# A change to a kernel

A Trainium2 kernel in raw Bass. Each change is traced through the code before it is run; then its result is given, and at the end why.

## The inputs

From the reference program:

~~~python
kernel_name = 'mk_flamingo_gated_d2_seqx_r8_0cca89'
~~~

The reference program's inputs, by name, type and shape:

~~~text
x: float32 [2, 512, 128]
ctx_1024: float32 [2, 32, 128]
mask_Bx1xSxS2_bk1: bool [2, 1, 512, 32]
g_xattn: float32 [2]
g_ffn: float32 [2]
L0_xattn_Wq: float32 [128, 128]
L0_xattn_bq: float32 [128]
L0_xattn_Wk: float32 [128, 128]
L0_xattn_bk: float32 [128]
L0_xattn_Wv: float32 [128, 128]
L0_xattn_bv: float32 [128]
L0_xattn_Wo: float32 [128, 128]
L0_xattn_bo: float32 [128]
L0_ffn_gamma1: float32 [128]
L0_ffn_Wq: float32 [128, 128]
L0_ffn_bq: float32 [128]
L0_ffn_Wdown: float32 [128, 64]
L0_ffn_bdown: float32 [64]
L0_ffn_Wup: float32 [64, 256]
L0_ffn_bup: float32 [256]
L0_ffn_Wo: float32 [128, 128]
L0_ffn_bo: float32 [128]
L0_ffn_gamma2: float32 [128]
L0_ffn_Wg: float32 [128, 8]
L0_ffn_bg: float32 [8]
L0_ffn_We: float32 [8, 128, 128]
L1_xattn_Wq: float32 [128, 128]
L1_xattn_bq: float32 [128]
L1_xattn_Wk: float32 [128, 128]
L1_xattn_bk: float32 [128]
L1_xattn_Wv: float32 [128, 128]
L1_xattn_bv: float32 [128]
L1_xattn_Wo: float32 [128, 128]
L1_xattn_bo: float32 [128]
L1_ffn_Wr: float32 [128, 64]
L1_ffn_br: float32 [64]
L1_ffn_Wup: float32 [64, 128, 32]
L1_ffn_bup: float32 [64, 32]
L1_ffn_Wgate: float32 [64, 128, 32]
L1_ffn_bgate: float32 [64, 32]
L1_ffn_Wdown: float32 [64, 32, 128]
L1_ffn_bdown: float32 [64, 128]
~~~

## The kernel

This version passes the check below. Parts that the changes do not touch are left out, as marked.

~~~python
from contextlib import ExitStack
import concourse.bass as bass
from concourse import mybir
ALU = mybir.AluOpType
ACT = mybir.ActivationFunctionType
AX = mybir.AxisListType
F32 = mybir.dt.float32
F32R = mybir.dt.float32r
U8 = mybir.dt.uint8
def at_least(eng, sem, value):
    if value > 0:
        eng.wait_ge(sem, value)
class Steps:
    def __init__(self, eng, sem):
        self.eng, self.sem, self.n = eng, sem, 0
    def mark(self, ins):
        ins.then_inc(self.sem, 1)
        self.n += 1
        return self.n
    def wait(self, n=None):
        self.eng.wait_ge(self.sem, self.n if n is None else n)
def gated_layers(nc, a, out):
    B, S, D = a["x"].shape
    C = a["ctx_1024"].shape[1]
    HD = 8
    H = D // HD
    T = B * S
    P = 128
    NT = T // P
    TB = S // P
    L = a["L0_ffn_Wdown"].shape[1]
    E0 = a["L0_ffn_We"].shape[0]
    E1, _, EH = a["L1_ffn_Wup"].shape
    G = 64
    NG = T // G
    BUDGET = NG * 16
    NC = E1 * EH // P
    EC = P // EH
    CH = P // C
    HC = H // CH
    HC9 = HD + 1
    SC = float(HD) ** -0.5
    HALF = T // 2
    GH = HALF // G
    assert P == D and B == 2 and HALF == S == 512 and 2 * E1 == P and H * C == 512
    with ExitStack() as ctx:
        def sb(name, shape, dt=F32):
            return ctx.enter_context(nc.sbuf_tensor(name, shape, dt))
        def bank(name):
            return ctx.enter_context(nc.psum_tensor(name, [P, 512], F32))
        def sem(name):
            return ctx.enter_context(nc.semaphore(name))
        x = sb("x_tok", [P, NT, D])
        ctx_in = sb("ctx_in", [B * C, D])
        bcol = sb("bcol", [P, 4])
        gcol = sb("gcol", [P, 4])
        tg = sb("tg", [P, 4])
        brow = sb("brow", [P, 8 * D + E0 + E1])
        maskt = sb("maskt", [P, NT, C], U8)
        fq_in = sb("fq_in", [P, D])
        fdown_in = sb("fdown_in", [P, L])
        fup_in = sb("fup_in", [L, 2 * D])
        bup_row = sb("bup_row", [1, 2 * D])
        bdown_col = sb("bdown_col", [L, 1])
        gam = sb("gam", [P, 2])
        fo = sb("fo", [P, D])
        wg = sb("wg", [P, E0])
        we = sb("we", [P, E0, D])
        wr = sb("wr", [P, E1])
        wup = sb("wup", [P, E1, EH])
        wgate = sb("wgate", [P, E1, EH])
        wdn = sb("wdn", [P, NC, D])
        bdn = sb("bdn", [P, 2, D])
        bug_in = sb("bug_in", [2 * NC, P])
        bug = sb("bug", [P, 2, NC])
        ident = sb("ident", [P, P])
        row0 = sb("row0", [P, P])
        headmask = sb("headmask", [P, H])
        jmask = sb("jmask", [P, CH])
        eps = sb("eps", [P, 3])
        neg = sb("neg", [P, 1])
        ones = sb("ones", [P, 512])
        swap = sb("swap", [P, P])
        samehalf = sb("samehalf", [P, P])
        low2high = sb("low2high", [P, P])
        upto = sb("upto", [P, P])
        high = sb("high", [P, 1])
        sel = sb("sel", [P, 2, NC, P], F32R)
        halfcol = sb("halfcol", [P, 2])
        sel_mark = sb("sel_mark", [P, 2])
        def before(name, shape, dt=F32):
            with nc.sbuf_tensor(name, shape, dt) as tensor:
                return tensor
        products = before("products", [P, 2, 2, H * H * HD])
        ws = before("ws", [P, NC, 2, 2, P], F32R)
        hg_high = sb("hg_high", [P, NC // 2, T])
        assert 2 * 2 * H * H * HD == NC * 2 * 2 * P == NC // 2 * T
        hg_low = sb("hg_low", [P, NC // 2, T])
        early = hg_low[:, :, :].rearrange("p c t -> p (c t)")
        def hidden_values(c, b):
            return (hg_low, hg_high)[c // (NC // 2)][:, c % (NC // 2), b * HALF:(b + 1) * HALF]
        taken = [0]
        def shared(*dims):
            n = 1
            for d in dims:
                n *= d
            part = early[:, taken[0]:taken[0] + n]
            taken[0] += n
            assert taken[0] <= NC // 2 * T
            names = "abc"[:len(dims)]
            return part.rearrange(f"p ({' '.join(names)}) -> p {' '.join(names)}", **dict(zip(names, dims)))
# ... lines 112 to 119 left out
        wqkv = sb("wqkv", [P, 3 * D])
        bqs = sb("bqs", [P, 2])
        st6 = sb("st6", [P, TB, 6])
        mv = sb("mv", [P, 4 * NT, 2])
        lnv = sb("lnv", [P, 4 * NT])
        rstd = sb("rstd", [P, 4 * NT])
        lnu = sb("lnu", [P, NT])
        ustd = sb("ustd", [P, NT])
        negm, nmr, nmu = [sb(n, [P, NT]) for n in ("negm", "nmr", "nmu")]
        y = sb("y", [P, 2, D])
        yB = shared(NT, D)
        yT = sb("yT", [P, 2, P])
        yTD = sb("yTD", [P, T])
        qT = sb("qT", [P, 2, P])
        mx = sb("mx", [P, 2, H])
        e = shared(2, 512)
        eT = shared(2, 512)
        den = sb("den", [P, 2, H])
        rec = sb("rec", [P, 2, H])
        o = sb("o", [P, 2, D])
        oT = sb("oT", [P, 2, D])
        qkv = shared(4, 3 * D)
        prod, prov = products[:, 0], products[:, 1]
        sB = sb("sB", [P, 2, H * H])
        eB = sb("eB", [P, 2, H * H])
# ... lines 145 to 150 left out
        h2 = sb("h2", [P, 2, D])
        h2T = sb("h2T", [P, P])
        gmx = sb("gmx", [P, NT])
        gex = sb("gex", [P, 2, E0])
        gsum = sb("gsum", [P, NT])
        grec = sb("grec", [P, NT])
        rmx = sb("rmx", [P, NT])
        rex = sb("rex", [P, 2, E1])
        rsum = sb("rsum", [P, NT])
        rrec = sb("rrec", [P, NT])
        rsc = sb("rsc", [P, TB, 2, E1])
        rT = sb("rT", [P, HALF])
        sort = [sb(f"sort{i}", [P, HALF]) for i in (0, 1)]
        gs = sb("gs", [P, GH])
        gmin = sb("gmin", [P, GH])
        xh = before("xh", [P, T], F32R)
        allgs = sb("allgs", [P, 2 * HALF])
        xl = before("xl", [P, T], F32R)
        junk = sb("junk", [P, 2, 2 * HALF], mybir.dt.bfloat16)
        small = sb("small", [P, 16, GH])
        lmax = sb("lmax", [1, 4])
        st2 = sb("st2", [P, 8])
        gt = sb("gt", [P, HALF])
        other = gt
        cum = sb("cum", [P, HALF])
# ... lines 176 to 180 left out
        larger = gsb[:, :, :].rearrange("p a t -> p (a t)").bitcast(mybir.dt.bfloat16).rearrange("p (k t) -> p k t", k=3)
        fsr = sb("fsr", [P, 2, HALF], F32R)
        hgate = allgs[:, :].rearrange("p (e d) -> p e d", e=E0)
        hgateT = gsb[:, 0:2, :].rearrange("p a t -> p (a t)")
        rden = sb("rden", [P, 2, TB])
        scale3 = sb("scale3", [P, 2, TB])
        fT = sb("fT", [P, T])
        diag = fT[:, :].rearrange("p (c q) -> p c q", c=GH)
        res = allgs[:, :].rearrange("p (t d) -> p t d", t=NT)
        pTA, pTB, pS0, pS1, pE0, pE1, pO, pW = [bank(n) for n in ("pTA", "pTB", "pS0", "pS1", "pE0", "pE1", "pO", "pW")]
        pS, pE = (pS0, pS1), (pE0, pE1)
        BC = (pS0, pS1, pTA, pTB)
        ld_x = [sem("ld_x0"), sem("ld_x1")]
        ld_ctx = sem("ld_ctx")
        ld_w = [[sem(f"ld_w{l}k"), sem(f"ld_w{l}qvo")] for l in (0, 1)]
        ld_gate = sem("ld_gate")
        ld_b = [sem("ld_b0"), sem("ld_b1")]
        ld_rows = [sem(f"ld_rows{k}") for k in range(3)]
        ld_mask = sem("ld_mask")
        ld_ffn0 = sem("ld_ffn0")
        ld_ffn1 = sem("ld_ffn1")
        ld_up = sem("ld_up")
        ld_bug = sem("ld_bug")
        stored = sem("stored")
        rows_zero = sem("rows_zero")
# ... lines 206 to 282 left out
        hg_pool = sem("hg_pool")
        rT_low = sem("rT_low")
        compared = sem("compared")
        counted = sem("counted")
        mask_done = sem("mask_done")
        fs_whole = sem("fs_whole")
        pick_vec = sem("pick_vec")
        pick_ps = sem("pick_ps")
        allgs_done = sem("allgs_done")
        fs_done = sem("fs_done")
        bc_ps = sem("bc_ps")
        h_done = sem("h_done")
        down_ps = sem("down_ps")
        fT_done = sem("fT_done")
        res_ps = sem("res_ps")
        res_done = sem("res_done")
        BO0, BOF, BO1, BV0, BV1, BQKV = (i * D for i in range(6))
        BG = BQKV + 3 * D
        BR = BG + E0
        SCHEDULE = []
        for stage, first, last, beside in (("A", -4, NT + 1, 0), ("B", -4, NT + 2, 6), ("C", -4, NT + 1, 6), ("D", -3, NT, 6)):
            new = [(stage, i) for i in range(first, last + 1)]
            pairs = 4 if stage == "C" else beside
            old, SCHEDULE = SCHEDULE[len(SCHEDULE) - beside:], SCHEDULE[:len(SCHEDULE) - beside]
            SCHEDULE += [step for pair in zip(old, new[:pairs]) for step in pair] + old[pairs:] + new[pairs:]
        PIECES = 8
        def piece(k):
            which, first, n = k // (PIECES // 2), k % (PIECES // 2) * (2 * NC // PIECES), 2 * NC // PIECES
            src = (wup, wgate)[which][:, first * EC:(first + n) * EC, :].rearrange("p (c j) h -> p c (j h)", c=n)
            return src, ws[:, first:first + n, which, 0, :], ws[:, first:first + n, which, 1, :]
        PARTS = 6
        def ahead(l, t):
            return l == 1 and 0 <= t < 2
        HP = 12
        UNITS = [(c, b) for c in range(NC) for b in range(2)]
        COUNTED = (0, 1, 2, 3, 4)
        COUNTS = [(c, c in COUNTED) for c in (0, 1, 5, 2, 6, 3, 4, 7)]
        SORT = []
        k = 2
        while k <= HALF:
            SORT.append((k, None))
            j = k // 4
            while j >= 1:
                SORT.append((k, j))
                j //= 2
            k *= 2
        MERGE = [(HALF, HALF // 2), (HALF, HALF // 4), (HALF, HALF // 8)]
# ... lines 330 to 332 left out
        def _(sp):
            def col(name):
                return a[name].rearrange("(n a) -> n a", a=1)
            def row(name):
                return a[name].rearrange("(a n) -> a n", a=1)
            def attention_weight(l, i):
                sp.dma_start(w_in[l][:, i, :], a[f"L{l}_xattn_" + ("Wq", "Wk", "Wv", "Wo")[i]]).then_inc(
                    ld_w[l][int(i != 1)], 16)
            xr = a["x"].rearrange("b (t p) d -> p (b t) d", p=P)
            sp.dma_start(ctx_in[:, :], a["ctx_1024"].rearrange("b s d -> (b s) d")).then_inc(ld_ctx, 16)
            for i in (1, 0):
                attention_weight(0, i)
            sp.dma_start(x[:, 0:TB, :], xr[:, 0:TB, :]).then_inc(ld_x[0], 16)
            attention_weight(0, 2)
            attention_weight(0, 3)
            sp.dma_start(x[:, TB:NT, :], xr[:, TB:NT, :]).then_inc(ld_x[1], 16)
            for i in (1, 2, 0, 3):
                attention_weight(1, i)
            sp.dma_start(bcol[:, 2:3], col("L1_xattn_bq")).then_inc(ld_b[1], 16)
            sp.dma_start(bcol[:, 3:4], col("L1_xattn_bk")).then_inc(ld_b[1], 16)
            sp.wait_ge(rows_zero, 1)
            sp.dma_start(brow[0:1, BV1:BV1 + D], row("L1_xattn_bv")).then_inc(ld_rows[1], 16)
            sp.dma_start(fdown_in[:, :], a["L0_ffn_Wdown"]).then_inc(ld_ffn0, 16)
            sp.dma_start(fup_in[:, :], a["L0_ffn_Wup"]).then_inc(ld_ffn0, 16)
            sp.dma_start(bup_row[:, :], row("L0_ffn_bup")).then_inc(ld_ffn0, 16)
            sp.dma_start(bdown_col[:, :], col("L0_ffn_bdown")).then_inc(ld_ffn0, 16)
            for i in range(2):
                sp.dma_start(gam[:, i:i + 1], col(f"L0_ffn_gamma{i + 1}")).then_inc(ld_ffn0, 16)
            sp.dma_start(fq_in[:, :], a["L0_ffn_Wq"]).then_inc(ld_ffn0, 16)
            sp.dma_start(fo[:, :], a["L0_ffn_Wo"]).then_inc(ld_ffn0, 16)
            sp.dma_start(wg[:, :], a["L0_ffn_Wg"]).then_inc(ld_ffn0, 16)
            sp.dma_start(we[:, :, :], a["L0_ffn_We"].rearrange("e d f -> d e f")).then_inc(ld_ffn0, 16)
            for i, w in enumerate(("bup", "bgate")):
                sp.dma_start(bug_in[i * NC:(i + 1) * NC, :],
                             a["L1_ffn_" + w].rearrange("(c j) h -> c (j h)", j=EC)).then_inc(ld_bug, 16)
            for name, at, n in (("L0_ffn_bq", BQKV, D), ("L0_ffn_bo", BOF, D), ("L0_ffn_bg", BG, E0),
                                ("L1_xattn_bo", BO1, D), ("L1_ffn_br", BR, E1)):
                sp.dma_start(brow[0:1, at:at + n], row(name)).then_inc(ld_rows[2], 16)
            mr = a["mask_Bx1xSxS2_bk1"].rearrange("b o (t p) c -> p (b o t) c", p=P)
            sp.dma_start(maskt[:, :, :], mr).then_inc(ld_mask, 16)
            sp.dma_start(wr[:, :], a["L1_ffn_Wr"]).then_inc(ld_ffn1, 16)
            sp.dma_start(wup[:, :, :], a["L1_ffn_Wup"].rearrange("e d h -> d e h")).then_inc(ld_up, 16)
            sp.dma_start(wgate[:, :, :], a["L1_ffn_Wgate"].rearrange("e d h -> d e h")).then_inc(ld_up, 16)
            sp.dma_start(wdn[:, :, :], a["L1_ffn_Wdown"].rearrange("(c j) h d -> (j h) c d", j=EC)).then_inc(ld_up, 16)
            sp.wait_ge(bdn_zero, 2)
            for b in range(2):
                sp.dma_start(bdn[b * E1:(b + 1) * E1, b, :], a["L1_ffn_bdown"]).then_inc(ld_up, 16)
            orr = out.rearrange("b (t p) d -> p (b t) d", p=P)
            for b in range(2):
                sp.wait_ge(res_done, TB * (b + 1))
                sp.dma_start(orr[:, b * TB:(b + 1) * TB, :], res[:, b * TB:(b + 1) * TB, :]).then_inc(stored, 16)
            sp.wait_ge(stored, 32)
        @block.gpsimd
        def _(pool):
            steps = Steps(pool, pool_steps)
            def mask_from(tile, value, *selects):
                steps.mark(nc.gpsimd.memset(tile, value))
                for op, fill, base, pattern, mult in selects:
                    steps.wait()
                    steps.mark(nc.gpsimd.affine_select(out=tile, in_=tile, compare_op=op, fill=fill, base=base,
                                                       pattern=pattern, channel_multiplier=mult))
# ... lines 394 to 403 left out
            def block_keys(l):
                pool.wait_ge(kT_done[l], 1)
                for b in range(B):
                    nc.gpsimd.tensor_tensor(
                        kblk[l][:, b, :, :],
                        kT[l][:, b * C:(b + 1) * C].unsqueeze(1).to_broadcast([P, H, C]),
                        headmask[:, :].unsqueeze(2).to_broadcast([P, H, C]), ALU.mult).then_inc(kblk_done, 1)
# ... lines 411 to 430 left out
            def mul_qk(t):
                pool.wait_ge(qkv_done, t + 1)
                at_least(pool, redqk, t - 1)
                q = qkv[:, t % 4, 0:D].rearrange("p (h d) -> p h d", h=H)
                k = qkv[:, t % 4, D:2 * D].rearrange("p (h d) -> p h d", h=H)
                nc.gpsimd.tensor_tensor(prod[:, t % 2, :].rearrange("p (h g d) -> p h g d", h=H, g=H),
                                        q.unsqueeze(2).to_broadcast([P, H, H, HD]),
                                        k.unsqueeze(1).to_broadcast([P, H, H, HD]), ALU.mult).then_inc(mulqk, 1)
            def mul_av(t):
                pool.wait_ge(eB_done, t + 1)
                at_least(pool, redav, t - 1)
                w = eB[:, t % 2, :].rearrange("p (h g) -> p h g", h=H)
                v = qkv[:, t % 4, 2 * D:3 * D].rearrange("p (d g) -> p d g", d=HD)
                nc.gpsimd.tensor_tensor(prov[:, t % 2, :].rearrange("p (h d g) -> p h d g", h=H, d=HD)[:, 0:HP],
                                        w[:, 0:HP].unsqueeze(2).to_broadcast([P, HP, HD, H]),
                                        v.unsqueeze(1).to_broadcast([P, HP, HD, H]), ALU.mult).then_inc(mulav, 1)
            def weight_low(k):
                pool.wait_ge(w_high, k + 1)
                src, high, low = piece(k)
                nc.gpsimd.tensor_tensor(low, src, high.bitcast(F32), ALU.subtract).then_inc(w_low, 1)
            def normalise_c(t):
                n = 2 * NT + t
                pool.wait_ge(rstd_done, n + 1)
                pool.wait_ge(yT_ps, n - 1)
                nc.gpsimd.tensor_scalar(y[:, n % 2, :], x[:, t, :], mv[:, n, 0:1], rstd[:, n:n + 1],
                                        ALU.subtract, ALU.mult).then_inc(yC_done, 1)
            for t in range(NT + 1):
                if t < NT:
# ... lines 459 to 469 left out
            for t in range(NT):
                pool.wait_ge(x_high, t + 1)
                pool.wait_ge(yT_done, 3 * NT + t + 1)
                cols = slice(t * P, (t + 1) * P)
                nc.gpsimd.tensor_tensor(xl[:, cols], yTD[:, cols], xh[:, cols].bitcast(F32), ALU.subtract).then_inc(x_low, 1)
            pool.wait_ge(rT_done, 2)
            nc.gpsimd.tensor_tensor(fsr[:, 1, :], rT[:, :], fsr[:, 0, :].bitcast(F32), ALU.subtract).then_inc(rT_low, 1)
            for u, (c, b) in enumerate(UNITS):
                pool.wait_ge(gsb_done, u + 1)
                if u == 0:
                    pool.wait_ge(rT_ps, 1)
                nc.gpsimd.tensor_tensor(hidden_values(c, b), gsb[:, u % 3, :], silu[:, u % 4, :],
                                        ALU.mult).then_inc(hg_pool, 1)
            pool.wait_ge(hg_pool, len(UNITS))
            for b in range(2):
                at_least(pool, sel_done, b)
                mask_from(sel_f32.rearrange("p (c j h) -> p c j h", c=NC, j=EC), 0.0,
                          (ALU.not_equal, 1.0, -b * E1, [[-EC, NC], [-1, EC], [0, EH]], 1))
                steps.wait()
                nc.gpsimd.memset(sel_mark[:, b:b + 1], 0.0).then_inc(sel_made, 1)
            pool.wait_ge(mask_done, 1)
            nc.gpsimd.tensor_tensor(fs[:, :], gt[:, :], rT[:, :], ALU.mult).then_inc(fs_whole, 1)
        @block.scalar
        def _(act):
            steps = Steps(act, act_steps)
            def col(name):
                return a[name].rearrange("(n a) -> n a", a=1)
            for i, g in enumerate(("g_xattn", "g_ffn")):
                act.dma_start(gcol[:, 2 * i:2 * i + 2], a[g].partition_broadcast(P)).then_inc(ld_gate, 16)
            act.dma_start(bcol[:, 1:2], col("L0_xattn_bk")).then_inc(ld_b[0], 16)
            act.dma_start(bcol[:, 0:1], col("L0_xattn_bq")).then_inc(ld_b[0], 16)
            act.wait_ge(rows_zero, 1)
            for name, at in (("L0_xattn_bv", BV0), ("L0_xattn_bo", BO0)):
                act.dma_start(brow[0:1, at:at + D], a[name].rearrange("(a n) -> a n", a=1)).then_inc(ld_rows[0], 16)
            nc.scalar.preload_act_table_set("exp_and_others")
            act.wait_ge(ld_gate, 32)
            nc.scalar.activation(tg[:, :], gcol[:, :], ACT.Tanh).then_inc(tg_done, 1)
            nc.scalar.preload_act_table_set("natural_log_exp_and_others")
            def setup0():
                act.wait_ge(setup_ps, 3)
                nc.scalar.activation(wT[0][:, 0, :], pE[0][:, 0:D], ACT.Copy).then_inc(wT_done, 1)
                nc.scalar.activation(wT[0][:, 2:4, :].rearrange("p i n -> p (i n)"), pE[0][:, D:3 * D],
                                     ACT.Copy).then_inc(wT_done, 1)
                act.wait_ge(ld_b[0], 32)
                steps.mark(nc.scalar.mul(bqs[:, 0:1], bcol[:, 0:1], SC))
                steps.wait()
            def weights_ready(k):
                if k in (0, 1, 2, 4):
                    act.wait_ge(part_ps, k + 1)
                if k == 0:
                    nc.scalar.activation(wT[1][:, 0:3, :].rearrange("p i n -> p (i n)"), pTB[:, P:P + 3 * D],
                                         ACT.Copy).then_inc(part_read, 1)
                elif k == 1:
                    steps.mark(nc.scalar.activation(wT[1][:, 3, :], pTB[:, P:2 * P], ACT.Copy))
                    nc.scalar.activation(bug[:, :, :].rearrange("p i c -> p (i c)"), pTB[:, 2 * P:2 * P + 2 * NC],
                                         ACT.Copy).then_inc(part_read, 1)
                    act.wait_ge(ld_b[1], 32)
                    steps.mark(nc.scalar.mul(bqs[:, 1:2], bcol[:, 2:3], SC))
                elif k == 2:
                    nc.scalar.activation(kT[1][:, :], pTB[:, P:P + B * C], ACT.Identity, bias=bcol[:, 3:4]).then_inc(kT_done[1], 1)
                    nc.scalar.activation(wdT[:, :], pTB[0:L, 2 * P:2 * P + D], ACT.Copy).then_inc(part_read, 1)
                elif k == 4:
                    kv = pTB[:, P:P + 2 * D].rearrange("p (g k d) -> p k g d", g=H, k=2)
# ... lines 533 to 568 left out
            def copy_oT(n):
                act.wait_ge(oT_ps, n + 1)
                at_least(act, w_ps, n - 1)
                nc.scalar.activation(oT[:, n % 2, :], pTB[:, 0:P], ACT.Copy).then_inc(oT_done, 1)
            def exponentials(k):
                act.wait_ge(e_shift, k + 1)
                nc.scalar.activation(e[:, k % 2, :], e[:, k % 2, :], ACT.Exp).then_inc(e_done, 1)
# ... lines 576 to 606 left out
            def normalise(t):
                act.wait_ge(rstd_done, NT + t + 1)
                k = steps.mark(nc.scalar.activation(nmu[:, t:t + 1], ustd[:, t:t + 1], ACT.Copy, scale=negm[:, t:t + 1]))
                steps.wait(std_step[t])
                steps.mark(nc.scalar.activation(nmr[:, t:t + 1], rstd[:, NT + t:NT + t + 1], ACT.Copy, scale=negm[:, t:t + 1]))
                steps.wait(k)
                at_least(act, yT_ps, NT + t - 1)
                nc.scalar.activation(y[:, t % 2, :], x[:, t, :], ACT.Identity, bias=nmu[:, t:t + 1],
                                     scale=ustd[:, t:t + 1]).then_inc(yB_ready, 1)
                steps.wait(k + 1)
                nc.scalar.activation(yB[:, t, :], x[:, t, :], ACT.Identity, bias=nmr[:, t:t + 1],
                                     scale=rstd[:, NT + t:NT + t + 1]).then_inc(yB_done, 1)
            def heads(i):
# ... lines 620 to 634 left out
                if 0 <= t < NT:
# ... lines 636 to 642 left out
                    at_least(act, h2T_ps, t - 1)
                    nc.scalar.activation(h2[:, t % 2, :], xp[:, t % 2, :], ACT.Copy, scale=rms[:, t:t + 1]).then_inc(h2_done, 1)
                if 0 <= t < NT:
                    act.wait_ge(h2T_ps, t + 1)
                    at_least(act, gl_ps, t)
                    nc.scalar.activation(h2T[:, :], pTB[:, P:2 * P], ACT.Copy).then_inc(h2T_done, 1)
                if 0 <= i + 2 < NT:
                    act.wait_ge(proj_ps, NT + i + 2 + 1)
                    at_least(act, mulav, i - 1)
                    at_least(act, mulav_vec, i - 1)
                    nc.scalar.activation(qkv[:, (i + 2) % 4, :], pS[i % 2][:, 0:3 * D], ACT.Copy).then_inc(qkv_done, 1)
                if 0 <= i + 4 < NT:
                    normalise(i + 4)
# ... lines 656 to 669 left out
            def router(i):
                if 0 <= i + 2 < NT:
                    copy_yT(3 * NT + i + 2)
                if 0 <= i < NT:
                    act.wait_ge(rmx_done, i + 1)
                    at_least(act, rsc_done, i - 1)
                    nc.scalar.activation(rex[:, i % 2, :], pS[i % 2][:, 0:E1], ACT.Exp, bias=rmx[:, i:i + 1],
                                         accum_out=rsum[:, i:i + 1]).then_inc(rex_done, 1)
# ... lines 678 to 689 left out
            act.wait_ge(rT_ps, 1)
            nc.scalar.activation(rT[:, :], pTB[:, :], ACT.Copy).then_inc(rT_done, 1)
            nc.scalar.activation(fsr[:, 0, :], pTB[:, :], ACT.Copy).then_inc(rT_done, 1)
            for u, (c, b) in enumerate(UNITS):
                act.wait_ge(up_ps, u + 1)
                if u >= 4:
                    act.wait_ge(hg_pool, u - 3)
                nc.scalar.activation(silu[:, u % 4, :], pS[b][:, :], ACT.Silu, bias=bug[:, 0, c:c + 1]).then_inc(silu_done, 1)
                act.wait_ge(gate_ps, u + 1)
                at_least(act, hg_pool, u - 2)
                nc.scalar.activation(gsb[:, u % 3, :], pE[b][:, :], ACT.Identity, bias=bug[:, 1, c:c + 1]).then_inc(gsb_done, 1)
            act.wait_ge(pick_ps, 1)
            for b in range(2):
                nc.scalar.activation(allgs[:, b * HALF:(b + 1) * HALF], (pTA, pTB)[b][:, :], ACT.Copy).then_inc(allgs_done, 1)
            for k, c in enumerate(COUNTED):
                act.wait_ge(compared, k + 1)
                at_least(act, counted, k)
                nc.scalar.activation(junk[:, 1, :], larger[:, k % 3, :], ACT.Copy,
                                     accum_out=small[:, 0, c:c + 1]).then_inc(counted, 1)
            for b in range(2):
                act.wait_ge(sel_made, b + 1)
                nc.scalar.activation(sel[:, b, :, :].rearrange("p c q -> p (c q)"), sel_f32, ACT.Copy).then_inc(sel_done, 1)
            for b in range(2):
                act.wait_ge(down_ps, b + 1)
                nc.scalar.activation(fT[:, b * HALF:(b + 1) * HALF], pE[b][:, :], ACT.Copy).then_inc(fT_done, 1)
        @block.tensor
        def _(pe):
            mm = nc.tensor.matmul
            transpose = nc.tensor.transpose
            def bias(dst, row):
                return mm(dst, row0[:, :], row, start=False, stop=True)
            def values(l, b, dst):
                mm(dst, ctx4[:, b, :, :].rearrange("p j k -> p (j k)"), wT[l][:, 2, :], start=True, stop=False)
                at = (BV0, BV1)[l]
                return bias(dst, brow[:, at:at + D])
            pe.wait_ge(consts, 1)
            pe.wait_ge(ld_ctx, 16)
            transpose(pO[:, 0:B * C], ctx_in[:, :], ident[0:B * C, 0:B * C]).then_inc(setup_ps, 1)
            pe.wait_ge(ld_w[0][0], 16)
            transpose(pE1[:, 0:D], w_in[0][:, 1, :], ident[:, :]).then_inc(setup_ps, 1)
            pe.wait_ge(ctx_done, 2)
            pe.wait_ge(wk_done, 1)
# ... lines 732 to 734 left out
            m.then_inc(setup_ps, 1)
            mm(pTA[:, 0:B * C], wT[0][:, 1, :], ctxT[:, :]).then_inc(setup_ps, 1)
            pe.wait_ge(wT_done, 2)
            pe.wait_ge(ld_rows[0], 32)
# ... lines 739 to 764 left out
            def queries_before(n):
                return min(n, NT) + min(max(n - 2 * NT, 0), NT)
            def transpose_y(n):
# ... lines 768 to 771 left out
                else:
                    pe.wait_ge(y_done, (n if n < NT else n - 2 * NT) + 1)
                if n == 0:
                    pe.wait_ge(kT_done[0], 1)
                at_least(pe, yT_done, n)
                at_least(pe, x_high, n - 3 * NT)
                at_least(pe, q_done, queries_before(n))
                transpose(pTA[:, 0:P], y[:, n % 2, :], ident[:, :]).then_inc(yT_ps, 1)
            def transpose_o(n):
                pe.wait_ge(o_done, n + 1)
                at_least(pe, oT_done, n)
                at_least(pe, part_read, min(n + 1, PARTS))
                transpose(pTB[:, 0:P], o[:, n % 2, :], ident[:, :]).then_inc(oT_ps, 1)
            def project_o(n, w, bo):
                pe.wait_ge(oT_done, n + 1)
                at_least(pe, w_read, n)
                if NT < n < 2 * NT:
                    pe.wait_ge(gex_done, n - NT)
                elif n >= 2 * NT:
                    pe.wait_ge(gex_done, NT)
                mm(pW[:, 0:D], oT[:, n % 2, :], w, start=True, stop=False)
                bias(pW[:, 0:D], bo).then_inc(w_ps, 1)
            def scores_bank_free(n):
                if n < 2:
                    pe.wait_ge(vblk_done, 2)
                    return
                st, t = divmod(n - 2, NT)
                pe.wait_ge(*((e_shift, t + 1), (qkv_done, t + 1), (e_shift, NT + t + 1), (rex_done, t + 1))[st])
# ... lines 800 to 867 left out
                def experts(half):
                    t = i - 3
                    if 0 <= t < NT:
                        at_least(pe, moe_read, t)
                        if t == 0:
                            pe.wait_ge(o_done, NT)
                        pe.wait_ge(hgT_done, 2 * t + 1 + half)
                        for k in range(half * E0 // 2, (half + 1) * E0 // 2):
                            m = mm(pO[:, P:2 * P], hgateT[:, k * P:(k + 1) * P], we[:, k, :], start=k == 0, stop=k == E0 - 1)
                        if half == 1:
                            m.then_inc(moe_ps, 1)
# ... lines 879 to 893 left out
            def router(i):
                if 0 <= i + 2 < NT:
                    transpose_y(3 * NT + i + 2)
                t = i + 1
                if 0 <= t < NT:
                    n = 3 * NT + t
                    pe.wait_ge(yT_done, n + 1)
                    scores_bank_free(n)
                    mm(pS[n % 2][:, 0:E1], yTD[:, t * P:(t + 1) * P], wr[:, :], start=True, stop=False)
                    bias(pS[n % 2][:, 0:E1], brow[:, BR:BR + E1]).then_inc(proj_ps, 1)
            for stage, i in SCHEDULE:
                if (stage, i) == ("B", -2):
# ... lines 906 to 911 left out
            def transpose_scores():
                pe.wait_ge(rsc_done, NT)
                for j in range(TB):
                    m = transpose(pTB[:, j * P:(j + 1) * P], rsc[:, j, :, :].rearrange("p b e -> p (b e)"), ident[:, :])
                m.then_inc(rT_ps, 1)
            def split_product(dst, c, which, b):
                cols = slice(b * HALF, (b + 1) * HALF)
                high, low = ws[:, c, which, 0, :], ws[:, c, which, 1, :]
                mm(dst, high, xh[:, cols], start=True, stop=False)
                mm(dst, high, xl[:, cols], start=False, stop=False)
                return mm(dst, low, xh[:, cols], start=False, stop=True)
# ... lines 923 to 927 left out
            for u, (c, b) in enumerate(UNITS):
# ... lines 929 to 932 left out
                at_least(pe, gsb_done, u - 1)
                split_product(pE[b][:, :], c, 1, b).then_inc(gate_ps, 1)
            pe.wait_ge(pick_vec, 1)
            pe.wait_ge(rT_done, 2)
            dg = diag.rearrange("p c q -> p (c q)")
            for b in range(2):
                m = mm((pTA, pTB)[b][:, :], ones[:, 0:P], dg[:, b * HALF:(b + 1) * HALF])
            m.then_inc(pick_ps, 1)
            pe.wait_ge(pick_vec, 2)
            transpose(pO[0:1, 0:P], st2[:, 0:1], ident[:, :]).then_inc(pick_ps, 1)
            pe.wait_ge(pick_vec, 3)
            mm(pO[:, 256:257], ones[0:1, 0:P], lmax[0:1, 0:1]).then_inc(pick_ps, 1)
            pe.wait_ge(pick_vec, 4)
            tie, incl = small[:, 2, :], small[:, 3, :]
            mm(pW[:, 0:GH], upto[:, :], tie, start=True, stop=False)
            mm(pW[:, 0:GH], samehalf[:, :], incl, start=False, stop=False)
            mm(pW[:, 0:GH], low2high[:, :], incl[:, GH - 1:GH].to_broadcast([P, GH]), start=False, stop=True).then_inc(pick_ps, 1)
            pe.wait_ge(pick_vec, 5)
            mm(pO[:, 0:2], swap[:, :], st2[:, 2:4]).then_inc(pick_ps, 1)
            pe.wait_ge(pick_vec, 6)
            mm(pW[:, 0:2], swap[:, :], st2[:, 4:6]).then_inc(pick_ps, 1)
            pe.wait_ge(silu_done, len(UNITS))
            pe.wait_ge(hg_pool, len(UNITS))
            pe.wait_ge(sel_done, 2)
            pe.wait_ge(allgs_done, 2)
            def spread(u):
                c, b = UNITS[u]
                at_least(pe, h_done, u - 3)
                for part in range(2):
                    if u == 0:
                        pe.wait_ge(fs_done, part + 1)
                    m = mm(BC[u % 4][:, :], sel[:, b, c, :], fsr[:, part, :], start=part == 0, stop=part == 1)
                m.then_inc(bc_ps, 1)
            for u in range(2):
                spread(u)
            for u, (c, b) in enumerate(UNITS):
                if u + 2 < len(UNITS):
                    spread(u + 2)
                if u == 3:
                    pe.wait_ge(fs_whole, 1)
                    for j in range(TB):
                        m = mm(pO[:, 2 * j:2 * j + 2], fs[:, j * P:(j + 1) * P], halfcol[:, :])
                    m.then_inc(den_ps, 1)
                pe.wait_ge(h_done, u + 1)
                mm(pE[b][:, :], wdn[:, c, :], hidden_values(c, b), start=c == 0, stop=False)
                if c == NC - 1:
                    mm(pE[b][:, :], bdn[:, b, :], fs[:, :], start=False, stop=True).then_inc(down_ps, 1)
            pe.wait_ge(h_done, len(UNITS))
            for b in range(2):
                pe.wait_ge(fT_done, b + 1)
                for j in range(TB):
                    m = transpose((pTA, pTB)[b][:, j * P:(j + 1) * P],
                                  fT[:, b * HALF + j * P:b * HALF + (j + 1) * P], ident[:, :])
                m.then_inc(res_ps, 1)
        @block.vector
        def _(dve):
            v = nc.vector
            steps = Steps(dve, vec_steps)
            v.memset(brow[:, :], 0.0).then_inc(rows_zero, 1)
            for k, val in enumerate((1e-5, 1e-11, 1e-6)):
                v.memset(eps[:, k:k + 1], val).then_inc(eps_set, 1)
            v.memset(bdn[E1:P, 0, :], 0.0).then_inc(bdn_zero, 1)
            v.memset(bdn[0:E1, 1, :], 0.0).then_inc(bdn_zero, 1)
            def masked_values(l, b, src):
                vv = src.rearrange("p (c j d) -> p c j d", c=HC, j=CH)
                v.tensor_copy(vblk[l][:, b, :, :, HD], jmask[:, :].unsqueeze(1).to_broadcast([P, HC, CH]))
                v.tensor_tensor(vblk[l][:, b, :, :, 0:HD], vv,
                                jmask[:, :].unsqueeze(1).unsqueeze(3).to_broadcast([P, HC, CH, HD]),
                                ALU.mult).then_inc(vblk_done, 1)
            def setup0():
                dve.wait_ge(setup_ps, 1)
                v.tensor_copy(ctxT[:, :], pO[:, 0:B * C]).then_inc(ctx_done, 1)
                v.tensor_copy(ctx4[:, :, :, :], pO[:, 0:B * C].rearrange("p (b k) -> p b k", b=B).unsqueeze(2)
                              .to_broadcast([P, B, CH, C])).then_inc(ctx_done, 1)
                dve.wait_ge(setup_ps, 2)
                v.tensor_copy(wT[0][:, 1, :], pE[1][:, 0:D]).then_inc(wk_done, 1)
            def weights_ready(k):
                if k in (3, 5):
# ... lines 1011 to 1016 left out
                elif k == 5:
# ... lines 1018 to 1023 left out
                    v.tensor_tensor(brow[0:1, BQKV + 2 * D:BQKV + 3 * D].rearrange("p (d g) -> p g d", g=H),
                                    kvp[:, 1], kvb[:, 1], ALU.add).then_inc(part_read, 1)
            def statistics(*tiles):
                for n in tiles:
# ... lines 1028 to 1030 left out
                for k, n in enumerate(tiles):
# ... lines 1032 to 1036 left out
                    else:
                        v.bn_aggr(mv[:, n, :], st6[:, n % TB, :]).then_inc(stats, 1)
            def normalise(n):
                t = n % NT
                dve.wait_ge(rstd_done, n + 1)
                at_least(dve, yT_ps, n - 1)
                v.tensor_scalar(y[:, n % 2, :], x[:, t, :], mv[:, n, 0:1], rstd[:, n:n + 1],
                                ALU.subtract, ALU.mult).then_inc(y_done, 1)
            def shifted_scores(l, t):
                n, k = 2 * l * NT + t, l * NT + t
# ... lines 1047 to 1239 left out
            dve.wait_ge(allgs_done, 2)
            dve.wait_ge(hg_pool, len(UNITS))
            for c, adds in COUNTS:
                if adds:
# ... lines 1244 to 1246 left out
                else:
                    steps.mark(v.tensor_scalar(junk[:, 0, :], allgs[:, :], gs[:, c:c + 1], None, ALU.is_gt, ALU.add,
                                               accum_out=count[:, c:c + 1]))
                    steps.wait()
            dve.wait_ge(counted, len(COUNTED))
            steps.mark(v.scalar_tensor_tensor(out=cand, in0=count, scalar=float(BUDGET), in1=count,
                                              op0=ALU.is_lt, op1=ALU.mult))
            steps.wait()
            v.tensor_reduce(st2[:, 0:1], cand, AX.X, ALU.max).then_inc(pick_vec, 1)
            dve.wait_ge(pick_ps, 2)
            v.tensor_reduce(lmax[0:1, 0:1], pO[0:1, 0:P], AX.X, ALU.max).then_inc(pick_vec, 1)
            dve.wait_ge(pick_ps, 3)
            steps.mark(v.tensor_scalar(tie, count, pO[:, 256:257], None, ALU.is_equal))
            steps.wait()
            v.tensor_tensor_scan(incl, ones[:, 0:GH], tie, 0.0, ALU.mult, ALU.add).then_inc(pick_vec, 1)
            dve.wait_ge(pick_ps, 4)
            steps.mark(v.scalar_tensor_tensor(out=key, in0=pW[:, 0:GH], scalar=-1.0, in1=tie, op0=ALU.add, op1=ALU.mult))
# ... lines 1264 to 1271 left out
            steps.wait()
            v.tensor_reduce(st2[:, 2:3], gsel, AX.X, ALU.min).then_inc(pick_vec, 1)
            dve.wait_ge(pick_ps, 5)
            thr, room, need = st2[:, 6:7], st2[:, 7:8], st2[:, 1:2]
# ... lines 1276 to 1278 left out
            steps.mark(v.tensor_scalar(eq[:, :], rT[:, :], thr, None, ALU.is_equal, ALU.add, accum_out=st2[:, 5:6]))
            v.tensor_scalar(gt[:, :], rT[:, :], thr, None, ALU.is_gt, ALU.add, accum_out=st2[:, 4:5]).then_inc(pick_vec, 1)
            steps.wait()
            steps.mark(v.tensor_tensor_scan(cum[:, :], ones[:, :], eq[:, :], 0.0, ALU.mult, ALU.add))
            dve.wait_ge(pick_vec, 6)
            dve.wait_ge(pick_ps, 6)
            steps.mark(v.tensor_scalar(need, pW[:, 0:1], st2[:, 4:5], -1.0, ALU.add, ALU.mult))
# ... lines 1286 to 1289 left out
            steps.wait()
            steps.mark(v.tensor_tensor(need, need, room, ALU.subtract))
            steps.wait()
            steps.mark(v.scalar_tensor_tensor(out=eq[:, :], in0=cum[:, :], scalar=need, in1=eq[:, :],
                                              op0=ALU.is_le, op1=ALU.mult))
            steps.wait()
            v.tensor_tensor(gt[:, :], gt[:, :], eq[:, :], ALU.add).then_inc(mask_done, 1)
            dve.wait_ge(mask_done, 1)
            dve.wait_ge(rT_low, 1)
            for part in range(2):
                v.tensor_tensor(fsr[:, part, :], gt[:, :], fsr[:, part, :].bitcast(F32), ALU.mult).then_inc(fs_done, 1)
            dve.wait_ge(hg_pool, len(UNITS))
            for u, (c, b) in enumerate(UNITS):
                dve.wait_ge(bc_ps, u + 1)
                part = hidden_values(c, b)
                v.tensor_tensor(part, BC[u % 4][:, :], part, ALU.mult).then_inc(h_done, 1)
                if u == 6:
                    dve.wait_ge(den_ps, 1)
                    steps.mark(v.tensor_scalar(rden[:, :, :], pO[:, 0:2 * TB].rearrange("p (j b) -> p b j", b=2),
                                               1e-6, None, ALU.add))
                    steps.wait()
                    steps.mark(v.reciprocal(scale3[:, :, :], rden[:, :, :]))
                    steps.wait()
                    steps.mark(v.tensor_scalar(rden[:, :, :], scale3[:, :, :], tg[:, 3:4], None, ALU.mult))
            steps.wait()
            for b in range(2):
                dve.wait_ge(res_ps, b + 1)
                for j in range(TB):
                    t = b * TB + j
                    v.scalar_tensor_tensor(out=res[:, t, :], in0=(pTA, pTB)[b][:, j * P:(j + 1) * P],
                                           scalar=rden[:, b, j:j + 1], in1=x[:, t, :],
                                           op0=ALU.mult, op1=ALU.add).then_inc(res_done, 1)
def kernel(**inputs):
    import numpy as _np
    import concourse.bacc as _bacc
    from concourse import mybir as _mybir
    from concourse.bass_utils import run_bass_kernel_spmd as _run
    nc = _bacc.Bacc("TRN2", target_bir_lowering=False, num_devices=1)
    arrays, args = {}, {}
    for name, value in inputs.items():
        arr = _np.ascontiguousarray(value)
        arrays[f"in_{name}"] = arr
        args[name] = nc.dram_tensor(f"in_{name}", arr.shape, _mybir.dt.from_np(arr.dtype), kind="ExternalInput").ap()
    out = nc.dram_tensor("out_0", inputs["x"].shape, _mybir.dt.float32, kind="ExternalOutput").ap()
    gated_layers(nc, args, out)
    r = _run(nc, [arrays], core_ids=[0])
    return r.results[0]["out_0"]
~~~

## The check

Each version is built for the chip and then run in the instruction-level simulator with its race detector on. The run must end, and the outputs must be finite and agree with the reference within bounds. A version can fail by a data race, a semaphore race, a deadlock, NaN or inf, wrong values, a read of memory that it has not written, or a refusal by the build. The simulator fills memory that was never written with NaN and refuses most reads of bytes that still belong to an earlier tile.

## Change 1, to the kernel above

~~~diff
--- before.py
+++ after.py
@@ -50,12 +50,15 @@
             return ctx.enter_context(nc.psum_tensor(name, [P, 512], F32))
         def sem(name):
             return ctx.enter_context(nc.semaphore(name))
+        def before(name, shape, dt=F32):
+            with nc.sbuf_tensor(name, shape, dt) as tensor:
+                return tensor
         x = sb("x_tok", [P, NT, D])
         ctx_in = sb("ctx_in", [B * C, D])
         bcol = sb("bcol", [P, 4])
         gcol = sb("gcol", [P, 4])
         tg = sb("tg", [P, 4])
-        brow = sb("brow", [P, 8 * D + E0 + E1])
+        brow = before("brow", [P, 8 * D + E0 + E1])
         maskt = sb("maskt", [P, NT, C], U8)
         fq_in = sb("fq_in", [P, D])
         fdown_in = sb("fdown_in", [P, L])
@@ -65,10 +68,14 @@
         gam = sb("gam", [P, 2])
         fo = sb("fo", [P, D])
         wg = sb("wg", [P, E0])
-        we = sb("we", [P, E0, D])
+        wd_high0 = sb("wd_high0", [P, 8 * D + E0 + E1], F32R)
+        wd_high0 = wd_high0[:, 0:NC // 2 * D].rearrange("p (c d) -> p c d", d=D)
+        we = before("we", [P, E0, D])
+        wd_high1 = sb("wd_high1", [P, NC // 2, D], F32R)
         wr = sb("wr", [P, E1])
-        wup = sb("wup", [P, E1, EH])
-        wgate = sb("wgate", [P, E1, EH])
+        w_up_gate = before("w_up_gate", [P, 2, E1, EH])
+        wup, wgate = w_up_gate[:, 0], w_up_gate[:, 1]
+        hr = sb("hr", [P, 2, 4, HALF], F32R)
         wdn = sb("wdn", [P, NC, D])
         bdn = sb("bdn", [P, 2, D])
         bug_in = sb("bug_in", [2 * NC, P])
@@ -88,9 +95,6 @@
         sel = sb("sel", [P, 2, NC, P], F32R)
         halfcol = sb("halfcol", [P, 2])
         sel_mark = sb("sel_mark", [P, 2])
-        def before(name, shape, dt=F32):
-            with nc.sbuf_tensor(name, shape, dt) as tensor:
-                return tensor
         products = before("products", [P, 2, 2, H * H * HD])
         ws = before("ws", [P, NC, 2, 2, P], F32R)
         hg_high = sb("hg_high", [P, NC // 2, T])
@@ -129,7 +133,8 @@
         y = sb("y", [P, 2, D])
         yB = shared(NT, D)
         yT = sb("yT", [P, 2, P])
-        yTD = sb("yTD", [P, T])
+        yTD = before("yTD", [P, T])
+        wd_low0 = sb("wd_low0", [P, NC // 2, D], F32R)
         qT = sb("qT", [P, 2, P])
         mx = sb("mx", [P, 2, H])
         e = shared(2, 512)
@@ -160,7 +165,10 @@
         rrec = sb("rrec", [P, NT])
         rsc = sb("rsc", [P, TB, 2, E1])
         rT = sb("rT", [P, HALF])
-        sort = [sb(f"sort{i}", [P, HALF]) for i in (0, 1)]
+        sorts = before("sorts", [P, 2, HALF])
+        sort = [sorts[:, i, :] for i in (0, 1)]
+        wd_low1 = sb("wd_low1", [P, NC // 2, D], F32R)
+        wd = ((wd_high0, wd_high1), (wd_low0, wd_low1))
         gs = sb("gs", [P, GH])
         gmin = sb("gmin", [P, GH])
         xh = before("xh", [P, T], F32R)
@@ -190,6 +198,7 @@
         pTA, pTB, pS0, pS1, pE0, pE1, pO, pW = [bank(n) for n in ("pTA", "pTB", "pS0", "pS1", "pE0", "pE1", "pO", "pW")]
         pS, pE = (pS0, pS1), (pE0, pE1)
         BC = (pS0, pS1, pTA, pTB)
+        RESULT = (pO, pW)
         ld_x = [sem("ld_x0"), sem("ld_x1")]
         ld_ctx = sem("ld_ctx")
         ld_w = [[sem(f"ld_w{l}k"), sem(f"ld_w{l}qvo")] for l in (0, 1)]
@@ -292,6 +301,12 @@
         fs_done = sem("fs_done")
         bc_ps = sem("bc_ps")
         h_done = sem("h_done")
+        wdn_high = sem("wdn_high")
+        wdn_low = sem("wdn_low")
+        h_high = sem("h_high")
+        h_low_pool = sem("h_low_pool")
+        h_low_vec = sem("h_low_vec")
+        down_used = sem("down_used")
         down_ps = sem("down_ps")
         fT_done = sem("fT_done")
         res_ps = sem("res_ps")
@@ -314,6 +329,7 @@
         def ahead(l, t):
             return l == 1 and 0 <= t < 2
         HP = 12
+        TAIL = [(c, b) for b in range(2) for c in range(NC)]
         UNITS = [(c, b) for c in range(NC) for b in range(2)]
         COUNTED = (0, 1, 2, 3, 4)
         COUNTS = [(c, c in COUNTED) for c in (0, 1, 5, 2, 6, 3, 4, 7)]
@@ -487,8 +503,17 @@
                           (ALU.not_equal, 1.0, -b * E1, [[-EC, NC], [-1, EC], [0, EH]], 1))
                 steps.wait()
                 nc.gpsimd.memset(sel_mark[:, b:b + 1], 0.0).then_inc(sel_made, 1)
+            for k in range(2):
+                pool.wait_ge(wdn_high, k + 1)
+                nc.gpsimd.tensor_tensor(wd[1][k][:, :, :], wdn[:, k * NC // 2:(k + 1) * NC // 2, :],
+                                        wd[0][k][:, :, :].bitcast(F32), ALU.subtract).then_inc(wdn_low, 1)
             pool.wait_ge(mask_done, 1)
             nc.gpsimd.tensor_tensor(fs[:, :], gt[:, :], rT[:, :], ALU.mult).then_inc(fs_whole, 1)
+            for u in range(0, len(TAIL), 2):
+                c, b = TAIL[u]
+                pool.wait_ge(h_high, u + 1)
+                nc.gpsimd.tensor_tensor(hr[:, 1, u % 4, :], hidden_values(c, b), hr[:, 0, u % 4, :].bitcast(F32),
+                                        ALU.subtract).then_inc(h_low_pool, 1)
         @block.scalar
         def _(act):
             steps = Steps(act, act_steps)
@@ -706,12 +731,22 @@
                 at_least(act, counted, k)
                 nc.scalar.activation(junk[:, 1, :], larger[:, k % 3, :], ACT.Copy,
                                      accum_out=small[:, 0, c:c + 1]).then_inc(counted, 1)
+            act.wait_ge(pick_vec, 1)
+            for k in range(2):
+                nc.scalar.activation(wd[0][k][:, :, :], wdn[:, k * NC // 2:(k + 1) * NC // 2, :], ACT.Copy).then_inc(wdn_high, 1)
             for b in range(2):
                 act.wait_ge(sel_made, b + 1)
                 nc.scalar.activation(sel[:, b, :, :].rearrange("p c q -> p (c q)"), sel_f32, ACT.Copy).then_inc(sel_done, 1)
-            for b in range(2):
+            def transposed_result(b):
                 act.wait_ge(down_ps, b + 1)
                 nc.scalar.activation(fT[:, b * HALF:(b + 1) * HALF], pE[b][:, :], ACT.Copy).then_inc(fT_done, 1)
+            for u, (c, b) in enumerate(TAIL):
+                act.wait_ge(h_done, u + 1)
+                at_least(act, down_used, u - 3)
+                nc.scalar.activation(hr[:, 0, u % 4, :], hidden_values(c, b), ACT.Copy).then_inc(h_high, 1)
+                if u == NC + 5:
+                    transposed_result(0)
+            transposed_result(1)
         @block.tensor
         def _(pe):
             mm = nc.tensor.matmul
@@ -956,34 +991,44 @@
             pe.wait_ge(sel_done, 2)
             pe.wait_ge(allgs_done, 2)
             def spread(u):
-                c, b = UNITS[u]
+                c, b = TAIL[u]
                 at_least(pe, h_done, u - 3)
                 for part in range(2):
                     if u == 0:
                         pe.wait_ge(fs_done, part + 1)
                     m = mm(BC[u % 4][:, :], sel[:, b, c, :], fsr[:, part, :], start=part == 0, stop=part == 1)
                 m.then_inc(bc_ps, 1)
-            for u in range(2):
+            def result(b):
+                pe.wait_ge(fT_done, b + 1)
+                for j in range(TB):
+                    m = transpose(RESULT[b][:, j * P:(j + 1) * P],
+                                  fT[:, b * HALF + j * P:b * HALF + (j + 1) * P], ident[:, :])
+                m.then_inc(res_ps, 1)
+            for u in range(4):
                 spread(u)
-            for u, (c, b) in enumerate(UNITS):
-                if u + 2 < len(UNITS):
-                    spread(u + 2)
+            pe.wait_ge(wdn_low, 2)
+            for u, (c, b) in enumerate(TAIL):
+                if u + 4 < len(TAIL):
+                    spread(u + 4)
                 if u == 3:
                     pe.wait_ge(fs_whole, 1)
                     for j in range(TB):
                         m = mm(pO[:, 2 * j:2 * j + 2], fs[:, j * P:(j + 1) * P], halfcol[:, :])
                     m.then_inc(den_ps, 1)
-                pe.wait_ge(h_done, u + 1)
-                mm(pE[b][:, :], wdn[:, c, :], hidden_values(c, b), start=c == 0, stop=False)
+                k, cc = divmod(c, NC // 2)
+                pe.wait_ge(h_high, u + 1)
+                mm(pE[b][:, :], wd[0][k][:, cc, :], hr[:, 0, u % 4, :], start=c == 0, stop=False)
+                mm(pE[b][:, :], wd[1][k][:, cc, :], hr[:, 0, u % 4, :], start=False, stop=False)
+                if u % 2 == 0:
+                    pe.wait_ge(h_low_pool, u // 2 + 1)
+                else:
+                    pe.wait_ge(h_low_vec, u // 2 + 1)
+                mm(pE[b][:, :], wd[0][k][:, cc, :], hr[:, 1, u % 4, :], start=False, stop=False).then_inc(down_used, 1)
                 if c == NC - 1:
                     mm(pE[b][:, :], bdn[:, b, :], fs[:, :], start=False, stop=True).then_inc(down_ps, 1)
-            pe.wait_ge(h_done, len(UNITS))
-            for b in range(2):
-                pe.wait_ge(fT_done, b + 1)
-                for j in range(TB):
-                    m = transpose((pTA, pTB)[b][:, j * P:(j + 1) * P],
-                                  fT[:, b * HALF + j * P:b * HALF + (j + 1) * P], ident[:, :])
-                m.then_inc(res_ps, 1)
+                if u == NC + 6:
+                    result(0)
+            result(1)
         @block.vector
         def _(dve):
             v = nc.vector
@@ -1299,11 +1344,24 @@
             for part in range(2):
                 v.tensor_tensor(fsr[:, part, :], gt[:, :], fsr[:, part, :].bitcast(F32), ALU.mult).then_inc(fs_done, 1)
             dve.wait_ge(hg_pool, len(UNITS))
-            for u, (c, b) in enumerate(UNITS):
+            def low_part(u):
+                if u > 0 and u % 2 == 1:
+                    dve.wait_ge(h_high, u + 1)
+                    v.tensor_tensor(hr[:, 1, u % 4, :], hidden_values(*TAIL[u]), hr[:, 0, u % 4, :].bitcast(F32),
+                                    ALU.subtract).then_inc(h_low_vec, 1)
+            def results(b):
+                dve.wait_ge(res_ps, b + 1)
+                for j in range(TB):
+                    t = b * TB + j
+                    v.scalar_tensor_tensor(out=res[:, t, :], in0=RESULT[b][:, j * P:(j + 1) * P],
+                                           scalar=rden[:, b, j:j + 1], in1=x[:, t, :],
+                                           op0=ALU.mult, op1=ALU.add).then_inc(res_done, 1)
+            for u, (c, b) in enumerate(TAIL):
                 dve.wait_ge(bc_ps, u + 1)
                 part = hidden_values(c, b)
                 v.tensor_tensor(part, BC[u % 4][:, :], part, ALU.mult).then_inc(h_done, 1)
-                if u == 6:
+                low_part(u - 1)
+                if u == 7:
                     dve.wait_ge(den_ps, 1)
                     steps.mark(v.tensor_scalar(rden[:, :, :], pO[:, 0:2 * TB].rearrange("p (j b) -> p b j", b=2),
                                                1e-6, None, ALU.add))
@@ -1311,14 +1369,11 @@
                     steps.mark(v.reciprocal(scale3[:, :, :], rden[:, :, :]))
                     steps.wait()
                     steps.mark(v.tensor_scalar(rden[:, :, :], scale3[:, :, :], tg[:, 3:4], None, ALU.mult))
-            steps.wait()
-            for b in range(2):
-                dve.wait_ge(res_ps, b + 1)
-                for j in range(TB):
-                    t = b * TB + j
-                    v.scalar_tensor_tensor(out=res[:, t, :], in0=(pTA, pTB)[b][:, j * P:(j + 1) * P],
-                                           scalar=rden[:, b, j:j + 1], in1=x[:, t, :],
-                                           op0=ALU.mult, op1=ALU.add).then_inc(res_done, 1)
+                    steps.wait()
+                if u == NC + 12:
+                    results(0)
+            low_part(len(TAIL) - 1)
+            results(1)
 def kernel(**inputs):
     import numpy as _np
     import concourse.bacc as _bacc
~~~

### Trace

1. The hunks in order:
   - `before` moves up. `brow`, `we`, `yTD`, the joint `w_up_gate` and the joint `sorts` become `before` tiles. Behind them come `wd_high0`, `wd_high1`, `hr`, `wd_low0`, `wd_low1`.
   - `RESULT = (pO, pW)`, six new semaphores, and `TAIL` (b-major).
   - Pool: `wdn_low` subtractions and low parts of even units.
   - ACT: high parts of `wdn`, high parts of hidden units, `transposed_result(0)` moved into the loop.
   - PE: `spread` over `TAIL` four ahead, three F32R matmuls per unit, `result(b)` into pO/pW.
   - DVE: low parts of odd units, den at u == 7, `results(0)` at u == 28.

2. Sizes. The asserts give H = 16, `2*2*H*H*HD` = 8192 = NC*512, so NC = 16 and EH = 32, T = 1024. E0*D must fill `allgs` (1024), so E0 = 8.
   - `brow` is 1024+8+64 = 1096 words; `wd_high0` is allocated with the same 1096 and cut to 1024 = 8*128.
   - `we` 1024, `wd_high1` 1024. `w_up_gate` 2*64*32 = 4096, `hr` 2*4*512 = 4096.
   - `yTD` 1024, `wd_low0` 1024. `sorts` 1024, `wd_low1` 1024.
   
   Each successor covers exactly its predecessor, so no growth and no neighbour is touched, as `products`/`ws`/`hg_high` already do. `wup`, `wgate`, `sort[i]` become views; `wup[:, :, :]` and the slicing in `piece` still have three dims.

3. Are the old contents dead at the first new write? ACT writes `wd[0]` after `act.wait_ge(pick_vec, 1)`. PE's own sequence shows what count 1 is: it waits 1, multiplies `diag`, then waits 2 for `st2[:, 0:1]`. The printed DVE increments are then 2 (st2), 3 (lmax), 4 (incl), 5 (st2[2:3]), 6 (gt), which agrees with `dve.wait_ge(pick_vec, 6)`. So count 1 comes from a left-out line that fills `diag`, from group values after the sort.
   - `brow`: the last printed bias read is the router's `brow[:, BR:BR + E1]`, followed by `proj_ps`, the router softmax, `rsc_done`, `rT_ps`; all before `diag`. Closed.
   - `we`: read by `experts`, before the router. Closed.

4. `yTD`: PE's router reads it, and Pool reads it for `xl`. Pool itself writes `wd_low0` only after `wdn_high`, thus after `pick_vec` 1. `sorts`: `wd_low1` is written by Pool after `wdn_high` 2, behind the same count. `exchange` and the definitions of `eq`, `fs`, `silu` are left out; whether `eq` is a view of a sort tile cannot be seen. No printed later line names `sort`.

5. `hr` over `wup`/`wgate`: their readers make `ws` (`w_high`, and `weight_low` with `w_low`), consumed by the up and gate products of UNITS. The first `hr` write needs `h_done` 1, which follows `hg_pool` 32. Closed. Does ACT read `wdn` after its load? All five loads raise `ld_up` (80); a wait that proves `wup` landed on this shared semaphore must be the full count, since the Trainium skill says partial counts prove no bytes. That wait stands in left-out lines; the up products depend on it, and ACT follows `up_ps`.

6. Operands. `wd[0][k]` is [P, 8, 128], source `wdn[:, 0:8, :]` and `[:, 8:16, :]`. Pool subtracts SBUF from SBUF into F32R, as `weight_low` does; no PSUM on Pool. `hr` is [P, 512] per slot. The matmuls pair F32R with F32R, and `bdn` with `fs` pairs F32 with F32. Each output is one 2 KiB bank.

7. Could the early part deadlock? ACT: `pick_vec` 1 (already met by `pick_ps` 1), two wd copies, then `sel_made` 1, 2. Pool: mask 0, `sel_made` 1, wait `sel_done` 1, mask 1, then `wdn_high` 1, 2, then `mask_done`. ACT's wd copies need nothing from Pool. DVE reaches `mask_done` needing PE picks, ACT's `allgs_done` and `counted`, which ACT gives before its wd copies, and `hg_pool`, which Pool signalled earlier. PE then waits `sel_done` 2 and `wdn_low` 2. No cycle.

8. Tail by hand, first trips. PE issues spread 0 to 3 into pS0, pS1, pTA, pTB; `silu_done` 32 and `allgs_done` 2 freed them. DVE trip 0 gives `h_done` 1, ACT `h_high` 1 in slot 0, Pool `h_low_pool` 1. PE trip 0: spread(4) waits `h_done` 1 (bank 0 read), then `h_high` 1, `h_low_pool` 0//2+1 = 1, `down_used` 1. DVE trip 2 calls `low_part(1)`: `h_high` 2, `h_low_vec` 1; PE trip 1 waits 1//2+1 = 1. DVE trip 2 needs only spread(2), already issued.

9. Middle trip u = 9, slot 1. ACT waits `down_used` 6, so unit 5's three matmuls are through; the Trainium skill says matmuls complete in program order. DVE's write of `hr[:, 1, 1]` waits `h_high` 10, which stands behind that `down_used`, so the old low part is read too. Pool's and DVE's reads of an old high slot precede `h_low_*`, which PE awaited before that increment. PE trip 5 in turn needs `h_low_vec` 3, given in DVE trip 6. No cycle. Does DVE read its own product without a wait? `h_high` 10 follows ACT's wait on `h_done` 10, so it is a semaphore order.

10. Den. PE trip 3 issues spread(7), waits `fs_whole` 1 (Pool, before its tail loop), writes pO. DVE trip 7 waits `bc_ps` 8 and `den_ps` 1; neither needs a later PE trip. The earlier pO and pW reads by DVE precede `mask_done`, hence `fs_whole`. `rden` ends with `steps.wait()`, so the next trips start after it.

11. Result 0. Unit 15 closes pE0 with the bdn matmul, `down_ps` 1. ACT at u = 21 waits it, writes fT's first half. PE trip 22 needs `h_high` 23, issued by ACT after that, then `fT_done` 1, and writes pO. DVE's read of pO at trip 7 precedes `h_done` 27, which spread(26) in trip 22 awaited. DVE at u = 28 needs spread(28) from PE trip 24 and `res_ps` 1 from trip 22. PE trips 23 and 24 need `h_low_vec` 12 at most (DVE trip 24). No cycle. ACT reads pE0 while PE writes pE1: other banks.

12. Last trips. DVE trip 31, then `low_part(31)` gives `h_low_vec` 16; PE trip 31 waits 31//2+1 = 16. Pool covers 0..30, sixteen increments. Then `down_ps` 2, fT half 1, result(1) into pW, `results(1)`. The removed `h_done` 32 wait guarded pTA/pTB, no longer written there. `res` in `allgs` is written after the DVE counts; `res_done` reaches 4 then 8 on one engine.

13. Values. hi·hi + lo·hi + hi·lo loses only lo·lo; pE[b] starts once at c == 0, and no other group opens in that bank. Accumulators are not cleared midway.

14. Forecast: a pass. The riskiest new access is `hr` slot reuse by three writers, closed by `at_least(act, down_used, u - 3)` with `h_high` behind it. Remaining doubt: left-out views of the sort tiles.

Verdict before the run: it passes the check (chance of passing: 84 in 100).

### Result

The version failed with a data race.

~~~text
RaceCondition: Single-core race (core 0)
WRITE(fup_in) without proper synchronization with prior op WRITE(brow) that updates ld_rows0 to 16, but this WRITE only waited on ld_rows0 >= 0. Both are SDMA packets (numbered per (queue, engine) ring, over the whole run, in the order their producers registered them): prior is packets on HWDGE queue of Activation (qActDynamicHW) engines 0 (#4 on engine 0); current is packets on HWDGE queue of SP (qSPDynamicHW) engines 0,1,2,3,4,5,6,7,8,9,10,11,12,13,14,15 (#15 on engine 0): different DMA queues, and nothing but a waited semaphore orders packets across queues. Remedy: wait the earlier DMA's se [cut]
Prior Instruction I-404 : ACT DMACopy wait:S[rows_zero]>=1 out=[dt.float32@brow_set+384:[[1096, 1], [1, 128]]] in=[dt.float32@in_L0_xattn_bv_set:[[128, 1], [1, 128]]] queue=qActDynamicHW mode=Copy oob_is_err=True cce_op=AluOpType.bypass single_packet=False ant_dge_precooked=True  update:S[ld_rows0]+=16
Current Instruction I-68 :  SP DMACopy out=[dt.float32@fup_in_set:[[256, 64], [1, 256]]] in=[dt.float32@in_L0_ffn_Wup_set:[[256, 64], [1, 256]]] queue=qSPDynamicHW mode=Copy oob_is_err=True cce_op=AluOpType.bypass single_packet=False ant_dge_precooked=False  update:S[ld_ffn0]+=16
~~~

## Trying a fix

The message puts the SP load of `fup_in` (I-68, `ld_ffn0`) on bytes of `brow` that the ACT load of `L0_xattn_bv` (I-404, `ld_rows0`) writes at `brow_set+384`, which is BV0 = 3*128; its remedy is cut. `before` releases its tile at once, so the next allocation takes those bytes. After the changed `brow = before(...)` line that is `maskt`, not `wd_high0`. In words per partition: `maskt` 0 to 64, `fq_in` to 192, `fdown_in` to 256, `fup_in` 256 to 512; the bias row occupies 384 to 512. Waits would only leave both live tiles overwriting each other. The repair puts the 1096-word `wd_high0` directly behind `brow`, reserving its whole range. The other `before` tiles of the change already have their equal-sized successor next.

~~~diff
--- before.py
+++ after.py
@@ -60,4 +60,6 @@
         tg = sb("tg", [P, 4])
         brow = before("brow", [P, 8 * D + E0 + E1])
+        wd_high0 = sb("wd_high0", [P, 8 * D + E0 + E1], F32R)
+        wd_high0 = wd_high0[:, 0:NC // 2 * D].rearrange("p (c d) -> p c d", d=D)
         maskt = sb("maskt", [P, NT, C], U8)
         fq_in = sb("fq_in", [P, D])
@@ -69,6 +71,4 @@
         fo = sb("fo", [P, D])
         wg = sb("wg", [P, E0])
-        wd_high0 = sb("wd_high0", [P, 8 * D + E0 + E1], F32R)
-        wd_high0 = wd_high0[:, 0:NC // 2 * D].rearrange("p (c d) -> p c d", d=D)
         we = before("we", [P, E0, D])
         wd_high1 = sb("wd_high1", [P, NC // 2, D], F32R)
~~~

With `wd_high0` allocated next, only it shares bytes with `brow`, and its first write follows `pick_vec` 1, after the router's last bias read. `maskt`, `fq_in`, `fdown_in` and `fup_in` move to bytes of their own. The sum of the retained tiles is unchanged, so space should hold. The first fault may have hidden one in the tail or in left-out views of the sort tiles; the printed counts of the tail close, so a pass is likely. Chance of passing: 88 in 100.

The patched version passed the check.

The run confirms that placing `wd_high0` directly behind `brow` removes the reported race, and no second fault showed; the patched version was not run on a chip. The patch cures the overlap by allocation, adds no wait and gives up no part of the change. No printed line shows another pair to mend: the change's other `before` tiles passed in the same run. The moved allocation is the whole patch, so no hunk is left untested.

## Why change 1 failed

The deciding rule is the code's stack allocation: `before` leaves its `with` at once, so the freed bytes go to whatever `sb` comes next. Before the change, an `sb` tile kept `brow` allocated to the end. The Trainium skill's DMA page adds that DMAs on different queues are ordered only by a waited completion semaphore. A chip could be harmed (not run): the bias row and the other load hold different data in the same bytes.

The trace in hindsight. Step 2 went wrong: "Each successor covers exactly its predecessor, so no growth and no neighbour is touched". It compared sizes and assumed that equal size means the same place, without checking which `sb` call follows each `before`. The tiles it cites as a model, `products`/`ws`/`hg_high`, are allocated one directly after the other in the code.

Step 3 inherited the error. It asked only when `wd_high0` overwrites `brow`, although the tiles in between are loaded while `brow` is in use. Step 14 then called the `hr` slots the riskiest access; the message does not concern them, and the patched version passed with them unchanged.

Step 11 also has a miscount that does not change its conclusion: `spread(26)` waits for `h_done` 26 - 3 = 23, not 27, and DVE's read of pO in trip 7 precedes 23 as well.

To carry over. When a tile is allocated and freed at once so that a later tile reuses its bytes, check that the very next allocation is the intended successor and large enough, and that its first write comes after the last use of the freed tile. If another tile can land there, follow the live range of every tile that does.
